# A change to a kernel

A Trainium2 kernel in raw Bass. Each change is traced through the code before it is run; then its result is given, and at the end why.

## The inputs

From the reference program:

~~~python
kernel_name = 'mk_lm_tower_d1_tok_ids2048_r4_351864'
~~~

The reference program's inputs, by name, type and shape:

~~~text
x: int32 [1, 2048]
L0_tok_emb_table: float32 [128, 512]
L0_tok_norm_weight: float32 [512]
L0_tok_proj_weight: float32 [512, 512]
L0_attn_Wq: float32 [16, 512, 32]
L0_attn_bq: float32 [16, 32]
L0_attn_Wk: float32 [16, 512, 32]
L0_attn_bk: float32 [16, 32]
L0_attn_Wv: float32 [16, 512, 32]
L0_attn_bv: float32 [16, 32]
L0_attn_Wo: float32 [512, 512]
L0_attn_bo: float32 [512]
L0_ffn_gate_w: float32 [512, 8]
L0_ffn_up_w: float32 [512, 2048]
L0_ffn_down_w: float32 [2048, 512]
L0_ffn_expert_weight: float32 [512, 512]
L0_ffn_ln_gamma: float32 [512]
L0_ffn_ln_beta: float32 [512]
~~~

## The kernel

This version passes the check below. Parts that the changes do not touch are left out, as marked.

~~~python
import concourse.bass as bass
from concourse import mybir
# ... lines 3 to 8 stand in the diff
AX = mybir.AxisListType
ABSMAX = bass.bass_isa.ReduceOp.absmax
P = 128
SEQ = 2048
DM = 512
KC = DM // P
HEADS = 16
HD = DM // HEADS
INTER = 2048
IC = INTER // P
NEXP = 8
GT = 512
GROUPS = SEQ // GT
TILES = GT // P
HQ = HEADS // 4
UNITS = HQ * TILES
UBUF = 4
RING = 3
EXPERT_BANK = (0, 1, 0, 0)
TOP = 14
# ... lines 29 to 36 stand in the diff
EPS_RMS = 1e-6
EPS_LN = 1e-5
def tower(nc, ids_col, emb, norm_w, proj_t, wq, wk, wv, bq, bk, bv, wo, bo, up, down, expert, gate, gamma, beta, out):
    ctx = ExitStack()
    with ctx:
        def sb(name, shape, dt):
            return ctx.enter_context(nc.sbuf_tensor(name, shape, dt))
        def sem(name):
            return ctx.enter_context(nc.semaphore(name))
        wo_hl = sb("wo_hl", [P, 2, KC, DM], F16)
        up_hl = sb("up_hl", [P, 2, KC, INTER], F16)
        ex_hl = sb("ex_hl", [P, 2, KC, DM], F16)
        dn_hl = sb("dn_hl", [P, 2, IC, DM], F16)
        gt_hl = sb("gt_hl", [P, 2, KC, NEXP], F16)
        sc_hl = sb("sc_hl", [P, 2, HEADS, P], F16)
        tk_hl = sb("tk_hl", [P, 2, DM], F16)
        oht = sb("oht", [P, SEQ], F16)
        lnc = sb("lnc", [P, SEQ // P, P], F32)
        val = sb("val", [P, DM], F32)
# ... lines 56 to 58 left out
        rawu = sb("rawu", [P, KC * INTER], F32)
        tokr = rawu[:, 0:1024].rearrange("p (b n) -> p b n", b=2)
        xrow = rawu[:, 1024:2048].rearrange("p (b n) -> p b n", b=2)
        h1 = rawu[:, 2048:4096].rearrange("p (j n) -> p j n", j=TILES)
        h1b = rawu[:, 4096:6144].rearrange("p (j n) -> p j n", j=TILES)
        xt_hl = rawu[:, 6144:8192].bitcast(F16).rearrange("p (a k t) -> p a k t", a=2, k=KC)
        rawd = sb("rawd", [P, IC * DM], F32)
        relu = rawd[:, 0:1024].rearrange("p (b n) -> p b n", b=2)
        sqr = rawd[:, 1024:2048].rearrange("p (b n) -> p b n", b=2)
        y = rawd[:, 2048:4096].rearrange("p (j n) -> p j n", j=TILES)
        fin = rawd[:, 4096:5120].rearrange("p (b n) -> p b n", b=2)
        sq_hl = rawd[:, 5120:5120 + RING * DM].bitcast(F16).rearrange("p (b a n) -> p b a n", b=RING, a=2)
        gam = rawd[:, 5120 + RING * DM:5120 + RING * DM + DM]
        bet = rawd[:, 5120 + RING * DM + DM:5120 + RING * DM + 2 * DM]
        raww = yt_hl[:, :, :, :].rearrange("p a k n -> p (a k n)").bitcast(F32).rearrange("p (k n) -> p k n", k=KC)
        rawe = probT[:, 1]
        probT0 = probT[:, 0].rearrange("p h t -> p (h t)").rearrange("p (b h t) -> p b h t", b=UBUF, h=4)
        wflat = dn_hl[:, :, :, :].rearrange("p a k n -> p (a k n)").bitcast(F32).rearrange("p (w k n) -> p w k n", w=4, k=KC)
        pj_sb, wq_sb, wk_sb, wv_sb = (wflat[:, i] for i in range(4))
        exf = ex_hl[:, :, :, :].rearrange("p a k n -> p (a k n)")
# ... lines 79 to 83 left out
        row = pflat[:, 0:DM]
        nrm = pflat[:, DM:2 * DM]
        colT = pflat[:, 2 * DM:3 * DM].rearrange("p (k v) -> p k v", k=KC)
        kT = pflat[:, 3 * DM:4 * DM].rearrange("p (k v) -> p k v", k=KC)
        tok = sb("tok", [P, DM], F32)
        sflat = sc_hl[:, :, :, :].rearrange("p a h v -> p (a h v)").bitcast(F32)
        bo_sb = sflat[:, 0:DM]
        qT = sflat[:, 2 * DM:3 * DM].rearrange("p (k v) -> p k v", k=KC)
# ... lines 92 to 97 stand in the diff
        lnb = sb("lnb", [P, 2], F32)
        idc = sb("idc", [P, SEQ // P], F32)
        tmpc2 = sb("tmpc2", [P, SEQ // P], F32)
        tmpc = sb("tmpc", [P, SEQ // P], F32)
# ... lines 102 to 109 stand in the diff
        inv = sb("inv", [P, 8], F32)
        scl = sb("scl", [P, 8], F32)
        kap = sb("kap", [P, 4], F32)
        stat = sb("stat", [P, 2, 8], F32)
        bn0 = sb("bn0", [P, 6], F32)
# ... lines 115 to 121 stand in the diff
        nmax = sb("nmax", [P, UBUF, 4], F32)
        rsum = sb("rsum", [P, UBUF, 4], F32)
        rinv = sb("rinv", [P, UBUF, 4], F32)
        bnx = sb("bnx", [P, TILES, 6], F32)
        mvx = sb("mvx", [P, TILES, 2], F32)
        vex = sb("vex", [P, TILES], F32)
# ... lines 128 to 135 left out
        SC, TK, VL, WO, EX, GA, UP, DN = range(8)
        KO, KE, KY = range(3)
        bank = [ctx.enter_context(nc.psum_tensor(f"bank{i}", [P, 512], F32)) for i in range(8)]
        psY, psU, psS, psT = bank[0:4], bank[4:6], bank[6], bank[7]
        def alone_bank(u):
            return psU[0] if u == UNITS - 1 else psU[1]
        count_bank = bank[0:3] + [psS]
        ld = {n: sem("ld_" + n) for n in ("idc", "emb", "nw", "proj", "wq", "wk", "wv", "bqk", "bv", "bo",
                                          "wo", "up0", "up1", "up2", "up3", "gate", "ex", "dn", "gam")}
        s_iota, s_pool0, s_dve, s_act = sem("s_iota"), sem("s_pool0"), sem("s_dve"), sem("s_act")
        s_ohr, s_cnt, s_lnraw, s_unseen, s_lnc = (sem(n) for n in ("s_ohr", "s_cnt", "s_lnraw", "s_unseen", "s_lnc"))
# ... lines 147 to 153 stand in the diff
            "s_whi", "s_wlo", "s_uphi", "s_uplo", "s_dnhi", "s_dnlo"))
        s_scored, s_added, s_max, s_exp, s_rec, s_norm, s_trn, s_pt = (sem(n) for n in (
            "s_scored", "s_added", "s_max", "s_exp", "s_rec", "s_norm", "s_trn", "s_pt"))
        s_pv, s_yh, s_yl = sem("s_pv"), sem("s_yh"), sem("s_yl")
        s_tg, s_wo, s_tokr, s_h1, s_bn, s_agg, s_ve, s_rs, s_x, s_xt, s_xh, s_xl, s_h1b = (sem(n) for n in (
            "s_tg", "s_wo", "s_tokr", "s_h1", "s_bn", "s_agg", "s_ve", "s_rs", "s_x", "s_xt", "s_xh", "s_xl", "s_h1b"))
        s_gate, s_top, s_rout, s_up, s_relu, s_sq, s_sh, s_sl, s_dn, s_ex, s_moe = (sem(n) for n in (
            "s_gate", "s_top", "s_rout", "s_up", "s_relu", "s_sq", "s_sh", "s_sl", "s_dn", "s_ex", "s_moe"))
        s_dt, s_yev, s_bny, s_aggy, s_vey, s_rsy, s_nb, s_zn, s_zg, s_fin, s_last = (sem(n) for n in (
            "s_dt", "s_yev", "s_bny", "s_aggy", "s_vey", "s_rsy", "s_nb", "s_zn", "s_zg", "s_fin", "s_last"))
        s_out = [sem("s_out0"), sem("s_out1")]
        def need(eng, s, value):
            if isinstance(value, int) and value <= 0:
                return
            eng.wait_ge(s, value)
        def bc(ap, n, dt_shape):
            return ap.unsqueeze(1).broadcast_to(dt_shape)
        block = ctx.enter_context(nc.Block())
        @block.sync
        def _(sp):
            for b in range(2):
                sp.sem_inc(s_out[b], 16)
            def load(dst, src, name):
                sp.dma_start(dst, src).then_inc(ld[name], 16)
# ... lines 178 to 181 left out
            for k in range(2):
                load(rawu[:, k * INTER:(k + 1) * INTER], up[k * P:(k + 1) * P, :], f"up{k}")
# ... lines 184 to 188 left out
            for k in range(2, KC):
                load(rawu[:, k * INTER:(k + 1) * INTER], up[k * P:(k + 1) * P, :], f"up{k}")
            load(wv_sb, wv.rearrange("(k p) n -> p k n", p=P), "wv")
            load(bv_sb, bv.partition_broadcast(P), "bv")
            load(raww, wo.rearrange("(k p) n -> p k n", p=P), "wo")
            load(rawe, expert.rearrange("(k p) n -> p k n", p=P), "ex")
            load(rawg[:, :, :], gate.rearrange("(k p) n -> p k n", p=P), "gate")
            load(rawd[:, :].rearrange("p (k n) -> p k n", k=IC), down.rearrange("(k p) n -> p k n", p=P), "dn")
# ... lines 197 to 201 left out
            with sp.Fori(0, GROUPS - 1) as g:
# ... lines 203 to 205 left out
            for j, done, count in ((0, s_fin, (GROUPS - 1) * TILES + 1), (2, s_last, 1),
                                   (1, s_fin, (GROUPS - 1) * TILES + 2), (3, s_last, 2)):
                sp.wait_ge(done, count)
                store(j, GROUPS - 1, h1[:, j])
            for b in range(2):
                sp.wait_ge(s_out[b], 16 * (GROUPS * TILES // 2 + 1))
        @block.gpsimd
        def _(pool):
            nc.gpsimd.iota(iota_vi, [[1, P]], base=0, channel_multiplier=0).then_inc(s_iota, 1)
            nc.gpsimd.memset(half[:, :], -0.5).then_inc(s_pool0, 1)
            nc.gpsimd.memset(root[:, :], 0.5).then_inc(s_pool0, 1)
            nc.gpsimd.memset(ident[:, :], 0.0).then_inc(s_pool0, 1)
# ... lines 218 to 222 left out
            for m in (ident[:, :], identh):
# ... lines 224 to 227 left out
            def rsqrt(dst, src, n):
                return nc.gpsimd.tensor_tensor(dst, src, half[:, 0:n], ALU.pow)
            def all_largest(dst, src, n):
                pool.wait_ge(s_mx, n)
                nc.gpsimd.partition_all_reduce(dst, src, P, ABSMAX).then_inc(s_am, 1)
# ... lines 233 to 238 left out
            nc.gpsimd.tensor_tensor(ohr_sum[:, 0], tiles[0], tiles[1], ALU.add).then_inc(s_tsum, 1)
            pool.wait_ge(s_tsum, 1)
            nc.gpsimd.tensor_tensor(ohr_sum[:, 1], ohr_sum[:, 0], tiles[2], ALU.add).then_inc(s_tsum, 1)
            token_norm(1)
            token_norm(2)
            all_largest(am[:, UP:UP + 1], mx[:, UP:UP + 1], 1)
            all_largest(am[:, SC:TK + 1], mx[:, SC:TK + 1], 2)
            def up_low(k):
                raw = rawu[:, k * INTER:(k + 1) * INTER]
                pool.wait_ge(s_uphi, k + 1)
                if k >= UP_SCALED:
                    nc.gpsimd.tensor_tensor(raw, raw, scl[:, UP:UP + 1].broadcast_to([P, INTER]), ALU.mult).then_inc(s_upsc, 1)
                    pool.wait_ge(s_upsc, k - UP_SCALED + 1)
                nc.gpsimd.tensor_tensor(up_hl[:, 1, k], raw, up_hl[:, 0, k], ALU.subtract).then_inc(s_uplo, 1)
            up_low(0)
            up_low(1)
            pool.wait_ge(s_mx, 3)
# ... lines 256 to 292 stand in the diff
            pool.wait_ge(s_whi, 2)
            raw, high, low = (w.rearrange("p k n -> p (k n)") for w in (rawe, ex_hl[:, 0], ex_hl[:, 1]))
            nc.gpsimd.tensor_tensor(raw, raw, scl[:, EX:EX + 1].broadcast_to([P, KC * DM]), ALU.mult).then_inc(s_exsc, 1)
            pool.wait_ge(s_exsc, 1)
            nc.gpsimd.tensor_tensor(low, raw, high, ALU.subtract).then_inc(s_exsc, 1)
            def shared_norm(pair, g):
# ... lines 299 to 303 left out
            def row_plus_beta(j, g):
                nc.gpsimd.tensor_tensor(h1b[:, j], h1[:, j], bet, ALU.add).then_inc(s_h1b, 1)
            def finish(j, g):
# ... lines 307 to 310 left out
                nc.gpsimd.tensor_tensor(fin[:, j % 2], y[:, j], h1b[:, j], ALU.add).then_inc(s_fin, 1)
            pool.wait_ge(ld["gam"], 32)
# ... lines 313 to 315 left out
            with pool.Fori(0, GROUPS - 1) as g:
# ... lines 317 to 325 left out
            before = 2 * (GROUPS - 1)
            tiles = (GROUPS - 1) * TILES
# ... lines 328 to 337 left out
            def last_sum(j):
                pool.wait_ge(s_zg, tiles + j + 1)
                nc.gpsimd.tensor_tensor(h1[:, j], y[:, j], h1b[:, j], ALU.add).then_inc(s_fin, 1)
# ... lines 341 to 349 left out
        def _(act):
            def copy(dst, src, scale=None):
                if scale is None:
                    return nc.scalar.copy(dst, src)
                return nc.scalar.activation(dst, src, ACT.Copy, scale=scale)
            act.wait_ge(s_rowT, 1)
            copy(colT, psS[:, :]).then_inc(s_colT, 1)
            act.wait_ge(s_proj, 1)
            copy(tok[:, :], psT[:, :]).then_inc(s_psb, 1)
            def ln_counts(b):
                act.wait_ge(s_cnt, b + 1)
                nc.scalar.activation(lnc[:, 4 * b:4 * b + 4, :].rearrange("p j v -> p (j v)"), count_bank[b][:, :], ACT.Ln,
                                     bias=lnb[:, 0:1]).then_inc(s_lnraw, 1)
            def push_down(b):
                act.wait_ge(s_lnraw, b + 1)
                nc.scalar.activation(unseen[:, b], lnc[:, 4 * b:4 * b + 4, :].rearrange("p j v -> p (j v)"), ACT.Relu,
                                     bias=lnb[:, 1:2], scale=-UNSEEN).then_inc(s_unseen, 1)
            ln_counts(0)
            ln_counts(1)
            for b in range(2):
                act.wait_ge(s_ohT, b + 1)
                copy(oht[:, b * 1024:(b + 1) * 1024], psU[b][:, :].bitcast(F16)).then_inc(s_oht, 1)
            push_down(0)
            act.wait_ge(s_rowT, 2)
            copy(colT, psS[:, :]).then_inc(s_colT, 1)
            ln_counts(2)
            push_down(1)
            push_down(2)
# ... lines 378 to 387 stand in the diff
                if k >= UP_SCALED:
                    last.then_inc(s_uphi, 1)
            def up_scaled(k):
                raw = rawu[:, k * INTER:(k + 1) * INTER]
                copy(raw, raw, scl[:, UP:UP + 1]).then_inc(s_uphi, 1)
            up_high(0)
            up_scaled(0)
            act.wait_ge(s_scl, 2)
            for j in range(4):
# ... lines 397 to 413 stand in the diff
                act.wait_ge(s_max, g * UNITS + u + 1)
                for h in range(4):
                    last = nc.scalar.activation(prob[:, u % UBUF, h, :], prob[:, u % UBUF, h, :], ACT.Exp,
                                                bias=nmax[:, u % UBUF, h:h + 1], accum_out=rsum[:, u % UBUF, h:h + 1])
                last.then_inc(s_exp, 1)
            def evac_probs_alone(u):
                act.wait_ge(s_trn, u + 1)
                copy(probT0[:, u % UBUF], alone_bank(u)[:, :].rearrange("p (h t) -> p h t", h=4)).then_inc(s_pt, 1)
            def evac_y_alone(j):
                act.wait_ge(s_pv, j + 1)
                act.wait_ge(s_wlo, 1)
                copy(yt_hl[:, 0, :, j * P:(j + 1) * P], (psT, psY[3])[j % 2][:, :].rearrange("p (q t) -> p q t", q=HQ)).then_inc(s_yh, 1)
            def evac_probs(u, g):
                q, j = u // TILES, u % TILES
                ps = psT
                act.wait_ge(s_trn, g * UNITS + u + 1)
                if u == TILES:
                    act.wait_ge(s_exsc, 2)
                if q >= 2 and j == 0:
                    act.wait_ge(s_pv, g * HQ + q - 1)
                copy(probT[:, q % 2, :, j * P:(j + 1) * P],
                     ps[:, :].rearrange("p (h t) -> p h t", h=4)).then_inc(s_pt, 1)
            def evac_y(q, g):
                act.wait_ge(s_pv, g * HQ + q + 1)
                copy(yt_hl[:, 0, q], psT[:, :]).then_inc(s_yh, 1)
            def token_rows(j, g, ps=psS):
# ... lines 440 to 442 left out
                copy(tokr[:, j % 2], ps[:, :], inv[:, TK:TK + 1]).then_inc(s_tokr, 1)
            def split_x(j, g, ps):
                act.wait_ge(s_xt, g * TILES + j + 1)
                copy(xt_hl[:, 0, :, j * P:(j + 1) * P],
                     ps[:, :].rearrange("p (k t) -> p k t", k=KC)).then_inc(s_xh, 1)
            def square(i, g):
                act.wait_ge(s_up, g * IC + i + 1)
                nc.scalar.activation(relu[:, i % 2], psU[i % 2][:, :], ACT.Relu,
                                     scale=2.0 ** -(XSHIFT + RSHIFT)).then_inc(s_relu, 1)
                act.wait_ge(s_relu, g * IC + i + 1)
                if i >= 2:
                    act.wait_ge(s_sl, g * IC + i - 1)
                nc.scalar.activation(sqr[:, i % 2], relu[:, i % 2], ACT.Square).then_inc(s_sq, 1)
                act.wait_ge(s_sq, g * IC + i + 1)
                if i >= RING:
                    act.wait_ge(s_dn, g * (IC - 1) + i - RING + 1)
                copy(sq_hl[:, i % RING, 0], sqr[:, i % 2]).then_inc(s_sh, 1)
            def norm_rows(j):
                nc.scalar.activation(y[:, j], y[:, j], ACT.Identity, scale=rsy[:, j:j + 1],
# ... lines 462 to 467 left out
            for u in range(UNITS):
# ... lines 469 to 472 left out
                if step == 0 and j >= 0:
                    evac_y_alone(j)
                if step == 1 and j >= 1:
                    act.wait_ge(s_uplo, KC)
                    split_x(j - 1, 0, psU[0])
# ... lines 478 to 498 stand in the diff
            split_x(TILES - 1, 0, psU[0])
            act.wait_ge(s_dnlo, 4)
            square(0, 0)
            with act.Fori(0, GROUPS - 1) as g:
                for i in range(IC):
# ... lines 504 to 524 left out
            for i in range(1, IC):
                square(i, GROUPS - 1)
            for j in range(2):
                act.wait_ge(s_nb, 2 * (GROUPS - 1) + j + 1)
                norm_rows(j)
        @block.vector
        def _(dve):
# ... lines 532 to 538 left out
            def wrap(ids_i, f, t):
                link(nc.vector.tensor_scalar(t, ids_i, 0.0, float(P), ALU.is_lt, ALU.mult))
                link(nc.vector.tensor_tensor(f, ids_i, t, ALU.add))
                link(nc.vector.tensor_scalar(f, f, float(P - 1), 0.0, ALU.min, ALU.max))
            def scales(a, b, n):
                dve.wait_ge(s_am, n)
                link(nc.vector.tensor_scalar(p2[:, a:b], am[:, a:b], 2.0 ** -100, 2.0 ** 100, ALU.max, ALU.min))
# ... lines 546 to 548 left out
                link(nc.vector.tensor_scalar(scl[:, a:b].bitcast(I32), p2[:, a:b].bitcast(I32), 0x7F800000, None,
                                             ALU.bitwise_xor))
                link(nc.vector.tensor_scalar(scl[:, a:b], scl[:, a:b], 2.0 ** (TOP - 1), None, ALU.mult))
                nc.vector.tensor_scalar(p2[:, a:b], scl[:, a:b], 1.0, None, ALU.mult).then_inc(s_scl, 1)
            def low(dst, src, high, col, s_high, s_low, n):
                dve.wait_ge(s_high, n)
                nc.vector.scalar_tensor_tensor(dst, src, scl[:, col:col + 1], high, ALU.mult,
# ... lines 556 to 558 left out
            dve.wait_ge(ld["idc"], 16)
            wrap(idc[:, :].bitcast(I32), tmpc2[:, :], tmpc[:, :])
            dve.wait_ge(ld["emb"], 16)
            link(nc.vector.tensor_tensor_reduce(out=tok[:, :], in0=row, in1=row, scale=1.0, scalar=0.0, op0=ALU.mult,
                                                op1=ALU.add, accum_out=stat[:, 0, 3:4]))
            nc.vector.tensor_scalar(stat[:, 0, 0:1], stat[:, 0, 3:4], 1.0 / DM, EPS_RMS, ALU.mult,
                                    ALU.add).then_inc(s_var0, 1)
            dve.wait_ge(ld["nw"], 16)
            dve.wait_ge(s_rs0, 1)
            nc.vector.scalar_tensor_tensor(row, row, stat[:, 1, 0:1], nrm, ALU.mult, ALU.mult).then_inc(s_row, 1)
            nc.vector.tensor_tensor(ohr, iota_v.unsqueeze(1).broadcast_to([P, SEQ // P, P]),
                                    tmpc2[:, :].unsqueeze(2).broadcast_to([P, SEQ // P, P]), ALU.is_equal).then_inc(s_ohr, 1)
            def up_largest(k):
                dve.wait_ge(ld[f"up{k}"], 16)
                link(nc.vector.tensor_reduce(mxs[:, k:k + 1], rawu[:, k * INTER:(k + 1) * INTER], AX.X, ALU.max,
# ... lines 574 to 576 left out
            link(nc.vector.tensor_tensor_reduce(out=nrm, in0=tok[:, :], in1=tok[:, :], scale=1.0, scalar=0.0,
                                                op0=ALU.mult, op1=ALU.add, accum_out=stat[:, 0, 3:4]))
            nc.vector.tensor_scalar(stat[:, 0, 1:2], stat[:, 0, 3:4], 1.0 / DM, EPS_RMS, ALU.mult,
                                    ALU.add).then_inc(s_var0, 1)
# ... lines 581 to 584 left out
            nc.vector.tensor_scalar(stat[:, 0, 2:3], stat[:, 0, 5:6], EPS_LN, None, ALU.add).then_inc(s_var0, 1)
# ... lines 586 to 588 left out
            dve.wait_ge(ld["bo"], 16)
            dve.wait_ge(s_row, 2)
            link(nc.vector.tensor_tensor(tok[:, :], tok[:, :], bo_sb, ALU.add))
# ... lines 592 to 598 left out
            dve.wait_ge(ld["bqk"], 32)
            dve.wait_ge(s_qkv, 1)
            for m in range(KC):
                last = nc.vector.tensor_scalar(qT[:, m], psU[0][:, m * P:(m + 1) * P], bqk[:, 0, m:m + 1], float(HD) ** -0.5,
                                               ALU.add, ALU.mult)
            last.then_inc(s_qk, 1)
            up_largest(2)
            dve.wait_ge(s_qkv, 2)
            for m in range(KC):
                last = nc.vector.tensor_scalar(kT[:, m], psU[1][:, m * P:(m + 1) * P], bqk[:, 1, m:m + 1], None, ALU.add)
            last.then_inc(s_qk, 1)
            up_largest(3)
            largest(UP, mxs[:, :], AX.X).then_inc(s_mx, 1)
            dve.wait_ge(s_mx, 1)
            scales(UP, UP + 1, 1)
# ... lines 614 to 619 left out
            dve.wait_ge(ld["bv"], 16)
            nc.vector.tensor_tensor(val[:, :], psT[:, :], bv_sb, ALU.add).then_inc(s_vsum, 1)
            dve.wait_ge(ld["gate"], 16)
            link(largest(GA, rawg[:, :, :], AX.XY))
            for j in range(4):
                low(sc_hl[:, 1].rearrange("p (c j) v -> p c j v", j=4)[:, :, j, :],
                    bank[j][:, :].rearrange("p (c v) -> p c v", v=P),
# ... lines 627 to 642 stand in the diff
            def undo_factors(which):
                if which == KO:
                    link(nc.vector.tensor_scalar(kap[:, KO:KO + 1], inv[:, VL:VL + 1], inv[:, WO:WO + 1], None, ALU.mult))
                    return
                link(nc.vector.tensor_scalar(kap[:, KE:KE + 1], inv[:, GA:GA + 1], inv[:, EX:EX + 1],
                                             2.0 ** (-2 * XSHIFT), ALU.mult, ALU.mult))
# ... lines 649 to 660 stand in the diff
                if tile is None:
                    tile = g * TILES + u % TILES
                dve.wait_ge(s_scored, g * UNITS + u + 1)
                need(dve, s_trn, g * UNITS + u + 1 - UBUF)
                nc.vector.scalar_tensor_tensor(
                    prob[:, u % UBUF], ps[:, :].rearrange("p (h v) -> p h v", h=4), inv[:, SC:SC + 1],
                    lnc[:, bass.ds(tile, 1), :].broadcast_to([P, 4, P]), ALU.mult, ALU.add).then_inc(s_added, 1)
                dve.wait_ge(s_added, g * UNITS + u + 1)
                nc.vector.tensor_reduce(nmax[:, u % UBUF], prob[:, u % UBUF], AX.X, ALU.max, negate=True).then_inc(s_max, 1)
            def normalise(u, g):
# ... lines 671 to 673 left out
                nc.vector.tensor_tensor(prob[:, u % UBUF], prob[:, u % UBUF],
                                        rinv[:, u % UBUF].unsqueeze(2).broadcast_to([P, 4, P]), ALU.mult).then_inc(s_norm, 1)
            def low_y(q, g):
                dve.wait_ge(s_yh, g * HQ + q + 1)
                nc.vector.tensor_tensor(yt_hl[:, 1, q], psT[:, :], yt_hl[:, 0, q], ALU.subtract).then_inc(s_yl, 1)
            def low_y_alone(j):
                dve.wait_ge(s_yh, j + 1)
                t = slice(j * P, (j + 1) * P)
                nc.vector.tensor_tensor(yt_hl[:, 1, :, t], (psT, psY[3])[j % 2][:, :].rearrange("p (q t) -> p q t", q=HQ),
                                        yt_hl[:, 0, :, t], ALU.subtract).then_inc(s_yl, 1)
            def residual(j, g, ps):
                dve.wait_ge(s_wo, g * TILES + j + 1)
                dve.wait_ge(s_tokr, g * TILES + j + 1)
                need(dve, s_h1b, g * TILES)
                nc.vector.scalar_tensor_tensor(h1[:, j], ps[:, :], kap[:, KO:KO + 1], tokr[:, j % 2], ALU.mult,
                                               ALU.add).then_inc(s_h1, 1)
# ... lines 690 to 695 left out
                nc.vector.tensor_scalar(vex[:, j:j + 1], mvx[:, j, 1:2], EPS_LN, 2.0 ** (-2 * XSHIFT), ALU.add,
# ... lines 697 to 703 left out
            def low_x(j, g, ps):
                dve.wait_ge(s_xh, g * TILES + j + 1)
                c = slice(j * P, (j + 1) * P)
                nc.vector.tensor_tensor(xt_hl[:, 1, :, c], ps[:, :].rearrange("p (k t) -> p k t", k=KC),
                                        xt_hl[:, 0, :, c], ALU.subtract).then_inc(s_xl, 1)
            def largest_logits(g):
                dve.wait_ge(s_gate, g + 1)
                carry_wait()
                for j in range(TILES):
                    last = nc.vector.max(top8[:, j], psS[:, j * NEXP:(j + 1) * NEXP])
                last.then_inc(s_top, 1)
            def routing(g):
                dve.wait_ge(s_top, g + 1)
                for j in range(TILES):
                    last = nc.vector.tensor_scalar(rout[:, j:j + 1], top8[:, j, 0:1], top8[:, j, 1:2], kap[:, KE:KE + 1],
                                                   ALU.add, ALU.mult)
                last.then_inc(s_rout, 1)
            def low_square(i, g):
                dve.wait_ge(s_sh, g * IC + i + 1)
                nc.vector.tensor_tensor(sq_hl[:, i % RING, 1], sqr[:, i % 2], sq_hl[:, i % RING, 0],
                                        ALU.subtract).then_inc(s_sl, 1)
            def expert_rows(j, g, ps=None):
# ... lines 726 to 729 left out
                nc.vector.tensor_scalar(y[:, j], (ps or psU[EXPERT_BANK[j]])[:, :], rout[:, j:j + 1], None, ALU.mult).then_inc(s_moe, 1)
            def shared_sum(j, g):
                dve.wait_ge(s_dt, g * TILES + j + 1)
                dve.wait_ge(s_moe, g * TILES + j + 1)
                nc.vector.scalar_tensor_tensor(y[:, j], psY[j][:, :], kap[:, KY:KY + 1], y[:, j], ALU.mult,
                                               ALU.add).then_inc(s_yev, 1)
# ... lines 736 to 741 left out
            def shared_norm(pair, g):
# ... lines 743 to 750 left out
                nc.vector.tensor_scalar(vey[:, c], mvy[:, c, 1], EPS_LN, None, ALU.add).then_inc(s_vey, 1)
            def last_rows(j, g):
# ... lines 753 to 757 left out
                nc.vector.tensor_scalar(vey[:, j:j + 1], mvy[:, j, 1:2], EPS_LN, None, ALU.add).then_inc(s_vey, 1)
            def last_scaled(j):
                link(nc.vector.scalar_tensor_tensor(y[:, j], y[:, j], mvy[:, j, 0:1], gam, ALU.subtract, ALU.mult))
            def last_sum(j, g):
                dve.wait_ge(s_rsy, 2 * g + j + 1)
                dve.wait_ge(s_h1b, g * TILES + j + 1)
                nc.vector.scalar_tensor_tensor(h1[:, j], y[:, j], rsy[:, j:j + 1], h1b[:, j], ALU.mult,
                                               ALU.add).then_inc(s_last, 1)
            for u in range(3):
                bias_and_max(u, 0, psY[u % 2], u // HQ)
            for u in range(UNITS):
# ... lines 769 to 772 left out
                if step == 0 and j >= 1:
                    layer_norm(j - 1, 0)
                if step == 1 and j >= 0:
                    low_y_alone(j)
                if step == 2 and j >= 1:
                    low_x(j - 1, 0, psU[0])
# ... lines 779 to 803 stand in the diff
                    dve.wait_ge(s_uplo, 2)
                    residual(j, 0, psY[2])
            low_y_alone(TILES - 1)
            residual(TILES - 2, 0, psY[2])
            undo_factors(KE)
            layer_norm(TILES - 2, 0)
            residual(TILES - 1, 0, psY[0])
            low_x(TILES - 2, 0, psU[0])
            layer_norm(TILES - 1, 0)
            low_x(TILES - 1, 0, psU[0])
            largest_logits(0)
            routing(0)
            with dve.Fori(0, GROUPS - 1) as g:
                for i in range(IC):
# ... lines 818 to 828 left out
                residual(0, g + 1, psT)
                shared_rows(0, g)
                residual(1, g + 1, psU[1])
                layer_norm(0, g + 1)
                shared_rows(1, g)
                residual(2, g + 1, psT)
# ... lines 835 to 838 left out
                residual(3, g + 1, psU[1])
# ... lines 840 to 851 left out
            for i in range(IC):
                low_square(i, GROUPS - 1)
                if i < TILES:
                    expert_rows(i, GROUPS - 1, psT)
            for j in range(TILES):
                last_rows(j, GROUPS - 1)
                if j >= 2:
                    last_scaled(j)
                if j == 3:
                    last_sum(2, GROUPS - 1)
                    last_sum(3, GROUPS - 1)
        @block.tensor
        def _(pe):
            mm = nc.tensor.matmul
            def split_product(dst, stat_hl, mov_hl, n, steps, start=True, stop=True):
                for k in range(steps):
                    for a, b in ((0, 0), (0, 1), (1, 0)):
                        last = mm(dst, stat_hl(a, k), mov_hl(b, k), start=start and k == 0 and a == b,
                                  stop=stop and k == steps - 1 and a == 1)
                return last
            def counts(b, dst):
                before = [ohr[:, i, :] for i in range(4)] if b == 1 else [] if b == 0 else [
                    ohr_sum[:, b - 2, i * P:(i + 1) * P] for i in range(4)]
                for j in range(4):
                    c = slice(j * P, (j + 1) * P)
                    earlier = before + [ohr[:, 4 * b + i, :] for i in range(j)]
                    for n, rows in enumerate(earlier):
                        mm(dst[:, c], ones[:, :], rows, start=n == 0, stop=False)
                    last = mm(dst[:, c], tri[:, :], ohr[:, 4 * b + j, :], start=not earlier, stop=True)
                last.then_inc(s_cnt, 1)
            def token_columns(n):
                pe.wait_ge(s_row, n + 1)
# ... lines 884 to 892 stand in the diff
            for k in range(KC):
                last = mm(psT[:, :], colT[:, k], pj_sb[:, k], start=k == 0, stop=k == KC - 1)
            last.then_inc(s_proj, 1)
            pe.wait_ge(s_ohr, 1)
            counts(0, bank[0])
            counts(1, bank[1])
            for j in range(SEQ // P):
                c = slice((j % 8) * P, (j % 8 + 1) * P)
                last = nc.tensor.transpose(psU[j // 8][:, :].bitcast(F16)[:, c], ohr[:, j, :], identh)
                if j % 8 == 7:
                    last.then_inc(s_ohT, 1)
            pe.wait_ge(s_tsum, 1)
# ... lines 905 to 908 left out
            for i, w in enumerate((wq_sb, wk_sb)):
                pe.wait_ge(ld["wq" if i == 0 else "wk"], 16)
                for m in range(KC):
                    for k in range(KC):
                        last = mm(psU[i][:, m * P:(m + 1) * P], w[:, k, m * P:(m + 1) * P], colT[:, k],
                                  start=k == 0, stop=k == KC - 1)
                last.then_inc(s_qkv, 1)
            pe.wait_ge(s_tsum, 2)
            counts(3, count_bank[3])
            pe.wait_ge(s_qk, 2)
            pe.wait_ge(s_lnraw, 3)
            for c in range(KC):
                for j in range(4):
                    r = slice(HD * j, HD * (j + 1))
                    last = mm(bank[j][:, c * P:(c + 1) * P], qT[r, c, :], kT[r, c, :], start=True, stop=True)
            last.then_inc(s_tab, 1)
            pe.wait_ge(ld["wv"], 16)
            for k in range(KC):
                last = mm(psT[:, :], colT[:, k], wv_sb[:, k], start=k == 0, stop=k == KC - 1)
            last.then_inc(s_qkv, 1)
            def table_rows(ps, t, q):
                for a in range(2):
                    last = mm(ps[:, :], oht[:, t], sc_hl[:, a, 4 * q:4 * q + 4, :].rearrange("p h v -> p (h v)"),
                              start=a == 0, stop=a == 1)
                last.then_inc(s_scored, 1)
            def score(u, g):
                q, j = u // TILES, u % TILES
                need(pe, s_added, g * UNITS + u)
                if u == 0:
                    need(pe, s_tokr, g * TILES)
                table_rows(psS, bass.ds(g * GT + j * P, P), q)
            def score_alone(u):
                j, q = u // HQ, u % HQ
                need(pe, s_added, u - 1)
                table_rows(psY[u % 2], slice(j * P, (j + 1) * P), q)
            def probs_transposed(ps, u):
                for h in range(4):
                    last = nc.tensor.transpose(ps[:, h * P:(h + 1) * P], prob[:, u % UBUF, h, :], ident[:, :])
                last.then_inc(s_trn, 1)
            def transpose_probs(u, g):
                pe.wait_ge(s_norm, g * UNITS + u + 1)
                need(pe, s_pt, g * UNITS + u)
                if u % TILES == 0 and u > 0:
                    pe.wait_ge(s_yl, g * HQ + u // TILES)
                if u == 0:
                    need(pe, s_h1, g * TILES)
                probs_transposed(psT, u)
# ... lines 956 to 985 left out
            def output_rows(j, ps, chunks):
                c = slice(j * P, (j + 1) * P)
                last = split_product(ps[:, :], lambda a, k: yt_hl[:, a, chunks[k], c], lambda b, k: wo_hl[:, b, chunks[k]],
                                     DM, len(chunks), start=chunks[0] == 0, stop=chunks[-1] == KC - 1)
                if chunks[-1] == KC - 1:
                    last.then_inc(s_wo, 1)
            def attention_out(j, g):
# ... lines 993 to 1002 left out
                output_rows(j, (psT, psU[1])[j % 2], (0, 1, 2, 3))
            def attention_out_alone(j, ps=psY[2], chunks=(0, 1)):
                need(pe, s_tokr, j)
                token_rows(j, 0)
                if ps is psY[2]:
                    need(pe, s_h1, j)
                pe.wait_ge(s_yl, j + 1)
                output_rows(j, ps, chunks)
            def transpose_rows(j, g, ps, bank_free):
                pe.wait_ge(s_x, g * TILES + j + 1)
                need(pe, *bank_free)
                for k in range(KC):
                    last = nc.tensor.transpose(ps[:, k * P:(k + 1) * P], xrow[:, j % 2, k * P:(k + 1) * P],
                                               ident[:, :])
                last.then_inc(s_xt, 1)
            def gate_logits(g):
                pe.wait_ge(s_tokr, (g + 1) * TILES)
                for j in range(TILES):
                    pe.wait_ge(s_xl, g * TILES + j + 1)
                    c = slice(j * P, (j + 1) * P)
                    last = split_product(psS[:, j * NEXP:(j + 1) * NEXP], lambda a, k: xt_hl[:, a, k, c],
                                         lambda b, k: gt_hl[:, b, k, :], NEXP, KC)
                last.then_inc(s_gate, 1)
            def up_chunk(i, g):
                if i >= 2:
                    pe.wait_ge(s_relu, g * IC + i - 1)
                c = slice(i * P, (i + 1) * P)
                split_product(psU[i % 2][:, :], lambda a, k: up_hl[:, a, k, c], lambda b, k: xt_hl[:, b, k, :], GT,
                              KC).then_inc(s_up, 1)
            def down_tile(j, i, g):
                c = slice(j * P, (j + 1) * P)
                return split_product(psY[j][:, :], lambda a, k: sq_hl[:, i % RING, a, c],
                                     lambda b, k: dn_hl[:, b, i], DM, 1, start=i == 0, stop=i == IC - 1)
            def down_chunk(i, g):
                pe.wait_ge(s_sl, g * IC + i + 1)
# ... lines 1038 to 1040 left out
            def expert_product(j, g, ps=None):
                if ps is not None:
                    pe.wait_ge(s_moe, g * TILES + j)
                elif j < 2:
                    pe.wait_ge(s_relu, g * IC + IC - 1 + j)
                else:
                    pe.wait_ge(s_moe, g * TILES + 2 * j - 3)
# ... lines 1048 to 1053 stand in the diff
            for u in range(UNITS):
# ... lines 1055 to 1060 stand in the diff
                        attend_alone(v)
                elif u > VAL_UNIT:
                    attend_alone(u - 1)
                j, step = u // HQ - 1, u % HQ
                if step == 0 and j >= 1:
                    transpose_rows(j - 1, 0, psU[0], (s_xl, j - 1))
# ... lines 1067 to 1073 left out
                if u == UNITS - 3:
                    attention_out_alone(TILES - 2, chunks=(0,))
                if u == UNITS - 2:
                    output_rows(TILES - 2, psY[2], (1,))
                if u == UNITS - 1:
                    output_rows(TILES - 2, psY[2], (2, 3))
            attend_alone(UNITS - 1)
            pe.wait_ge(s_added, UNITS)
# ... lines 1082 to 1087 stand in the diff
            pe.wait_ge(s_dnlo, 4)
            with pe.Fori(0, GROUPS - 1) as g:
                gate_logits(g)
                for i in range(IC):
                    up_chunk(i, g)
                    if i > TILES and i % TILES == 1:
# ... lines 1094 to 1100 left out
                pe.wait_ge(s_exsc, 2)
# ... lines 1102 to 1107 left out
                pe.wait_ge(s_sl, g * IC + IC)
                down_tile(0, IC - 1, g).then_inc(s_dt, 1)
                attention_out(1, g + 1)
                down_tile(1, IC - 1, g).then_inc(s_dt, 1)
                attention_out(2, g + 1)
                transpose_rows(0, g + 1, psY[0], (s_yev, g * TILES + 1))
                down_tile(2, IC - 1, g).then_inc(s_dt, 1)
# ... lines 1115 to 1119 left out
                down_tile(3, IC - 1, g).then_inc(s_dt, 1)
                pe.wait_ge(s_moe, g * TILES + 4)
            gate_logits(GROUPS - 1)
            for i in range(IC):
                up_chunk(i, GROUPS - 1)
                if i == 0:
                    pe.wait_ge(s_top, GROUPS)
                if i > 0:
                    down_chunk(i - 1, GROUPS - 1)
                if i < TILES:
                    expert_product(i, GROUPS - 1, psT)
            pe.wait_ge(s_sl, GROUPS * IC)
            for j in range(TILES):
                down_tile(j, IC - 1, GROUPS - 1).then_inc(s_dt, 1)
def kernel(x, L0_tok_emb_table, L0_tok_norm_weight, L0_tok_proj_weight, L0_attn_Wq, L0_attn_bq, L0_attn_Wk,
# ... lines 1135 to 1139 left out
    def heads_last(w):
        return np.asarray(w).transpose(1, 0, 2).reshape(DM, DM)
    def column(b):
        return np.asarray(b).reshape(KC, P).T
    given = {
# ... lines 1145 to 1147 left out
        "bv": np.asarray(L0_attn_bv).reshape(DM), "wo": L0_attn_Wo, "bo": L0_attn_bo, "up": L0_ffn_up_w,
# ... lines 1149 to 1161 left out
~~~

## The check

Each version is built for the chip and then run in the instruction-level simulator with its race detector on. The run must end, and the outputs must be finite and agree with the reference within bounds. A version can fail by a data race, a semaphore race, a deadlock, NaN or inf, wrong values, a read of memory that it has not written, or a refusal by the build. The simulator fills memory that was never written with NaN and refuses most reads of bytes that still belong to an earlier tile.

## Change 1, to the kernel above

~~~diff
--- before.py
+++ after.py
@@ -3,6 +3,7 @@
 from contextlib import ExitStack
 F32 = mybir.dt.float32
 F16 = mybir.dt.float16
+BF16 = mybir.dt.bfloat16
 I32 = mybir.dt.int32
 ALU = mybir.AluOpType
 ACT = mybir.ActivationFunctionType
@@ -29,8 +30,10 @@
 XSHIFT = 11
 RSHIFT = 17
 UP_SCALED = 1
-DN_BY_POOL = 2
 WARM_UP = 10
+KEEP_BUSY = 10
+DN_UNITS = (5, 6, 8, 9)
+EXPERT_UNIT = 11
 VAL_UNIT = 3
 TINY = 1e-18
 UNSEEN = 1e28
@@ -92,6 +95,7 @@
         iota_v = sflat[:, 3 * DM:3 * DM + P]
         iota_vi = sflat[:, 3 * DM + P:3 * DM + 2 * P].bitcast(I32)
         identh = sflat[:, 3 * DM + 2 * P:3 * DM + 2 * P + P // 2].bitcast(F16)
+        scrap = up_hl[:, 1, KC - 1].bitcast(F32).rearrange("p (b c v) -> p b c v", b=2, c=KC)
         ident = sb("ident", [P, P], F32)
         tri = sb("tri", [P, P], F16)
         ones = sb("ones", [P, P], F16)
@@ -102,8 +106,7 @@
         bqk = sb("bqk", [P, 2, KC], F32)
         rawg = sb("rawg", [P, KC, NEXP], F32)
         mxs = sb("mxs", [P, 4], F32)
-        ssq = sb("ssq", [P, 4], F32)
-        ams = sb("ams", [P, 4], F32)
+        ams = sb("ams", [P, 1], F32)
         mx = sb("mx", [P, 8], F32)
         am = sb("am", [P, 8], F32)
         p2 = sb("p2", [P, 8], F32)
@@ -115,7 +118,7 @@
         carrier = sb("carrier", [P, 1], F32)
         expt = sb("expt", [P, 1], F32)
         root = sb("root", [P, 4], F32)
-        ssw = sb("ssw", [P, 2], F32)
+        ssw = sb("ssw", [P, 3], F32)
         amw = sb("amw", [P, 2], F32)
         nmean = sb("nmean", [P, TILES], F32)
         half = sb("half", [P, TILES], F32)
@@ -147,7 +150,7 @@
         s_var0, s_rs0, s_row, s_rowT, s_colT, s_proj, s_psb = (sem(n) for n in (
             "s_var0", "s_rs0", "s_row", "s_rowT", "s_colT", "s_proj", "s_psb"))
         s_qkv, s_qk, s_tab, s_ohT, s_oht = sem("s_qkv"), sem("s_qk"), sem("s_tab"), sem("s_ohT"), sem("s_oht")
-        s_tsum, s_upsc, s_dnsc, s_dnraw, s_exsc, s_vsum, s_ssq, s_ams, s_ssw, s_amw = (sem(n) for n in ("s_tsum", "s_upsc", "s_dnsc", "s_dnraw", "s_exsc", "s_vsum", "s_ssq", "s_ams", "s_ssw", "s_amw"))
+        s_tsum, s_upsc, s_dnsc, s_gram, s_exsc, s_vsum, s_ssq, s_ams, s_ssw, s_amw = (sem(n) for n in ("s_tsum", "s_upsc", "s_dnsc", "s_gram", "s_exsc", "s_vsum", "s_ssq", "s_ams", "s_ssw", "s_amw"))
         s_mx, s_am, s_scl = sem("s_mx"), sem("s_am"), sem("s_scl")
         s_hi, s_lo, s_val = sem("s_hi"), sem("s_lo"), sem("s_val")
         s_whi, s_wlo, s_uphi, s_uplo, s_dnhi, s_dnlo = (sem(n) for n in (
@@ -256,37 +259,30 @@
             nc.gpsimd.partition_all_reduce(am[:, VL:VL + 1], mx[:, VL:VL + 1], P, ABSMAX).then_inc(s_amw, 1)
             nc.gpsimd.partition_all_reduce(am[:, GA:GA + 1], mx[:, GA:GA + 1], P, ABSMAX).then_inc(s_amw, 1)
             pool.wait_ge(s_ssw, 2)
-            nc.gpsimd.partition_all_reduce(amw[:, :], ssw[:, :], P, ABSMAX).then_inc(s_amw, 1)
+            nc.gpsimd.partition_all_reduce(amw[:, :], ssw[:, 0:2], P, ABSMAX).then_inc(s_amw, 1)
             pool.wait_ge(s_amw, 3)
             nc.gpsimd.tensor_tensor(am[:, WO:EX + 1], amw[:, :], root[:, 0:2], ALU.pow).then_inc(s_am, 1)
             up_low(2)
-            pool.wait_ge(s_ssq, 4)
-            nc.gpsimd.partition_all_reduce(ams[:, :], ssq[:, :], P, ABSMAX).then_inc(s_ams, 1)
+            pool.wait_ge(s_ssw, 3)
+            nc.gpsimd.partition_all_reduce(ams[:, :], ssw[:, 2:3], P, ABSMAX).then_inc(s_ams, 1)
             pool.wait_ge(s_ams, 1)
-            nc.gpsimd.tensor_tensor(ams[:, 0:2], ams[:, 0:2], ams[:, 2:4], ALU.add).then_inc(s_ams, 1)
-            pool.wait_ge(s_ams, 2)
-            nc.gpsimd.tensor_tensor(ams[:, 0:1], ams[:, 0:1], ams[:, 1:2], ALU.add).then_inc(s_ams, 1)
-            pool.wait_ge(s_ams, 3)
-            nc.gpsimd.tensor_tensor(am[:, DN:DN + 1], ams[:, 0:1], root[:, 0:1], ALU.pow).then_inc(s_am, 1)
+            nc.gpsimd.tensor_tensor(am[:, DN:DN + 1], ams[:, :], root[:, 0:1], ALU.pow).then_inc(s_am, 1)
             up_low(3)
             def down_low(k):
                 raw = rawd[:, k * 2048:(k + 1) * 2048]
                 pool.wait_ge(s_dnhi, k + 1)
-                if k != DN_BY_POOL:
-                    pool.wait_ge(s_dnraw, k + 1 - (k > DN_BY_POOL))
-                else:
-                    nc.gpsimd.tensor_tensor(raw, raw, scl[:, DN:DN + 1].broadcast_to([P, INTER]), ALU.mult).then_inc(s_dnsc, 1)
-                    pool.wait_ge(s_dnsc, 1)
+                nc.gpsimd.tensor_tensor(raw, raw, scl[:, DN:DN + 1].broadcast_to([P, INTER]), ALU.mult).then_inc(s_dnsc, 1)
+                pool.wait_ge(s_dnsc, k + 1)
                 nc.gpsimd.tensor_tensor(dn_hl[:, 1, 4 * k:4 * k + 4], raw.rearrange("p (k n) -> p k n", k=4),
                                         dn_hl[:, 0, 4 * k:4 * k + 4], ALU.subtract).then_inc(s_dnlo, 1)
             def row_norm(j, g):
                 pool.wait_ge(s_ve, g * TILES + j + 1)
                 rsqrt(rsx[:, j:j + 1], vex[:, j:j + 1], 1).then_inc(s_rs, 1)
+            down_low(0)
             row_norm(0, 0)
-            down_low(0)
             down_low(1)
+            down_low(2)
             row_norm(1, 0)
-            down_low(2)
             down_low(3)
             row_norm(2, 0)
             row_norm(3, 0)
@@ -378,10 +374,6 @@
             ln_counts(3)
             push_down(3)
             nc.scalar.activation(expt[:, :], half[:, 0:1], ACT.Exp)
-            def row_squares(n, w, l):
-                act.wait_ge(ld[l], 16)
-                nc.scalar.activation(up_hl[:, 1, 2 + n], w.rearrange("p k n -> p (k n)"), ACT.Square,
-                                     accum_out=ssw[:, n:n + 1]).then_inc(s_ssw, 1)
             def up_high(k):
                 act.wait_ge(s_scl, 1)
                 last = copy(up_hl[:, 0, k], rawu[:, k * INTER:(k + 1) * INTER], scl[:, UP:UP + 1])
@@ -397,17 +389,14 @@
                 copy(sc_hl[:, 0].rearrange("p (c j) v -> p c j v", j=4)[:, :, j, :],
                      bank[j][:, :].rearrange("p (c v) -> p c v", v=P), scl[:, SC:SC + 1]).then_inc(s_hi, 1)
             up_high(1)
-            def down_squares(k):
-                act.wait_ge(ld["dn"], 16)
-                nc.scalar.activation(dn_hl[:, 1, 4 * k:4 * k + 4].rearrange("p k n -> p (k n)"),
-                                     rawd[:, k * 2048:(k + 1) * 2048], ACT.Square,
-                                     accum_out=ssq[:, k:k + 1]).then_inc(s_ssq, 1)
-            def down_scaled(k):
-                raw = rawd[:, k * 2048:(k + 1) * 2048]
-                act.wait_ge(s_dnraw, k - (k > DN_BY_POOL))
-                copy(raw, raw, scl[:, DN:DN + 1]).then_inc(s_dnraw, 1)
+            def output_high():
+                act.wait_ge(s_scl, 3)
+                copy(wo_hl[:, 0], raww, scl[:, WO:WO + 1]).then_inc(s_whi, 1)
+            def expert_high():
+                act.wait_ge(s_vsum, 1)
+                copy(ex_hl[:, 0], rawe, scl[:, EX:EX + 1]).then_inc(s_whi, 1)
             def down_high(k):
-                act.wait_ge(s_dnhi, k)
+                act.wait_ge(s_scl, 4)
                 copy(dn_hl[:, 0, 4 * k:4 * k + 4].rearrange("p k n -> p (k n)"), rawd[:, k * 2048:(k + 1) * 2048],
                      scl[:, DN:DN + 1]).then_inc(s_dnhi, 1)
             def exps(u, g):
@@ -478,21 +467,16 @@
                 if step == 2 and j >= 0:
                     act.wait_ge(s_uplo, 1)
                     token_rows(j, 0)
-                if u == 0:
-                    row_squares(0, raww, "wo")
+                if u in (0, 3):
+                    up_high(2 + u // 3)
                 if u == 1:
-                    row_squares(1, rawe, "ex")
                     copy(tk_hl[:, 0], tok[:, :], scl[:, TK:TK + 1]).then_inc(s_hi, 1)
-                if 2 <= u < 6:
-                    down_squares(u - 2)
-                if u == 7:
-                    down_high(1)
-                if u == 8:
-                    down_scaled(1)
-                if u in (9, 10):
-                    down_high(u - 7)
-                if u == 13:
-                    down_scaled(3)
+                if u == 2:
+                    output_high()
+                if u in DN_UNITS:
+                    down_high(DN_UNITS.index(u))
+                if u == EXPERT_UNIT:
+                    expert_high()
             evac_y_alone(TILES - 1)
             token_rows(TILES - 1, 0)
             split_x(TILES - 2, 0, psU[0])
@@ -627,16 +611,8 @@
                     sc_hl[:, 0].rearrange("p (c j) v -> p c j v", j=4)[:, :, j, :], SC, s_hi, s_lo, j + 1)
             dve.wait_ge(s_vsum, 1)
             largest(VL, val[:, :], AX.X).then_inc(s_mx, 1)
-            def up_high(k):
-                dve.wait_ge(s_uphi, k)
-                nc.vector.tensor_scalar(up_hl[:, 0, k], rawu[:, k * INTER:(k + 1) * INTER], scl[:, UP:UP + 1], None,
-                                        ALU.mult).then_inc(s_uphi, 1)
-            def output_high():
-                nc.vector.tensor_scalar(wo_hl[:, 0], raww, scl[:, WO:WO + 1], None, ALU.mult).then_inc(s_whi, 1)
             def output_low():
                 low(wo_hl[:, 1], raww, wo_hl[:, 0], WO, s_whi, s_wlo, 1)
-            def expert_high():
-                nc.vector.tensor_scalar(ex_hl[:, 0], rawe, scl[:, EX:EX + 1], None, ALU.mult).then_inc(s_whi, 1)
             def gate_split():
                 nc.vector.tensor_scalar(gt_hl[:, 0], rawg[:, :, :], scl[:, GA:GA + 1], None, ALU.mult).then_inc(s_whi, 1)
                 low(gt_hl[:, 1], rawg[:, :, :], gt_hl[:, 0], GA, s_whi, s_wlo, 3)
@@ -649,12 +625,13 @@
                 link(nc.vector.tensor_scalar(kap[:, KY:KY + 1], inv[:, UP:UP + 1], 2.0 ** RSHIFT, None, ALU.mult))
                 link(nc.vector.tensor_scalar(kap[:, KY:KY + 1], kap[:, KY:KY + 1], kap[:, KY:KY + 1], inv[:, DN:DN + 1],
                                              ALU.mult, ALU.mult))
-            def down_high(k):
-                raw = rawd[:, k * 2048:(k + 1) * 2048].rearrange("p (k n) -> p k n", k=4)
-                nc.vector.tensor_scalar(dn_hl[:, 0, 4 * k:4 * k + 4], raw, scl[:, DN:DN + 1], None, ALU.mult).then_inc(s_dnhi, 1)
-            def down_scaled(k):
-                raw = rawd[:, k * 2048:(k + 1) * 2048]
-                nc.vector.tensor_scalar(raw, raw, scl[:, DN:DN + 1], None, ALU.mult).then_inc(s_dnraw, 1)
+            def column_squares(n, ps):
+                dve.wait_ge(s_gram, n + 1)
+                need(dve, s_ssw, n - 1)
+                nc.vector.tensor_tensor_reduce(out=scrap[:, n % 2], in0=ps[:, :].rearrange("p (c v) -> p c v", c=KC),
+                                               in1=ident[:, :].unsqueeze(1).broadcast_to([P, KC, P]), scale=1.0,
+                                               scalar=0.0, op0=ALU.mult, op1=ALU.add,
+                                               accum_out=ssw[:, n:n + 1]).then_inc(s_ssw, 1)
             def carry_wait():
                 nc.vector.tensor_copy(carrier[:, :], half[:, 0:1])
             def bias_and_max(u, g, ps=psS, tile=None):
@@ -779,25 +756,18 @@
                 if u in (0, 1, 2):
                     counts_done(u + 1)
                 if u == 0:
-                    up_high(2)
+                    column_squares(0, psU[0])
+                    column_squares(1, psS)
                 if u == 2:
                     scales(VL, GA + 1, 3)
                     nc.vector.tensor_scalar(val[:, :], val[:, :], scl[:, VL:VL + 1], None, ALU.mult).then_inc(s_val, 1)
                     undo_factors(KO)
                 if u == 3:
                     low(tk_hl[:, 1], tok[:, :], tk_hl[:, 0], TK, s_hi, s_lo, 5)
-                    output_high()
-                if u == 4:
                     output_low()
+                    column_squares(2, psU[0])
                 if u == 5:
-                    up_high(3)
-                if u == 6:
                     scales(DN, DN + 1, 4)
-                    down_high(0)
-                if u == 8:
-                    down_scaled(0)
-                if u == 11:
-                    expert_high()
                 if u == UNITS - 1:
                     gate_split()
                 if step == 3 and 0 <= j < TILES - 2:
@@ -884,9 +854,11 @@
                 for k in range(KC):
                     last = nc.tensor.transpose(psS[:, k * P:(k + 1) * P], row[:, k * P:(k + 1) * P], ident[:, :])
                 last.then_inc(s_rowT, 1)
+            def keep_busy(ps, n):
+                for i in range(n):
+                    mm(ps[:, 0:P], ident[:, :], ident[:, :], start=True, stop=True)
             pe.wait_ge(s_pool0, 10)
-            for i in range(WARM_UP):
-                mm(psT[:, 0:P], ident[:, :], ident[:, :], start=True, stop=True)
+            keep_busy(psT, WARM_UP)
             token_columns(0)
             pe.wait_ge(ld["proj"], 16)
             pe.wait_ge(s_colT, 1)
@@ -1048,6 +1020,20 @@
                 c = slice(j * P, (j + 1) * P)
                 split_product((ps or psU[EXPERT_BANK[j]])[:, :], lambda a, k: xt_hl[:, a, k, c], lambda b, k: ex_hl[:, b, k], DM,
                               KC).then_inc(s_ex, 1)
+            def gram(ps, raw, chunks, n, stop):
+                for c in range(KC):
+                    for k in chunks:
+                        w = raw[:, k * DM + c * P:k * DM + (c + 1) * P].bitcast(BF16).rearrange(
+                            "p (v two) -> p v two", two=2)[:, :, 1]
+                        last = mm(ps[:, c * P:(c + 1) * P], w, w, start=k == 0, stop=k == stop)
+                if chunks[-1] == stop:
+                    last.then_inc(s_gram, 1)
+            pe.wait_ge(ld["wo"], 16)
+            pe.wait_ge(s_qk, 2)
+            gram(psU[0], raww.rearrange("p k n -> p (k n)"), range(KC), 0, KC - 1)
+            pe.wait_ge(ld["ex"], 16)
+            pe.wait_ge(s_lnraw, GROUPS)
+            gram(psS, rawe.rearrange("p k n -> p (k n)"), range(KC), 1, KC - 1)
             pe.wait_ge(s_lo, 4)
             for u in range(3):
                 score_alone(u)
@@ -1055,6 +1041,10 @@
                 if u < UNITS - 3:
                     score_alone(u + 3)
                 transpose_probs_alone(u)
+                if u == 2:
+                    pe.wait_ge(ld["dn"], 16)
+                    pe.wait_ge(s_ssw, 1)
+                    gram(psU[0], rawd, range(IC), 2, IC - 1)
                 if u == VAL_UNIT:
                     pe.wait_ge(s_val, 1)
                     for v in range(u):
@@ -1082,6 +1072,7 @@
             attention_out_alone(TILES - 1, psY[0])
             output_rows(TILES - 1, psY[0], (2, 3))
             transpose_rows(TILES - 2, 0, psU[0], (s_pt, UNITS))
+            keep_busy(psU[1], KEEP_BUSY)
             transpose_rows(TILES - 1, 0, psU[0], (s_xl, TILES - 1))
             pe.wait_ge(s_wlo, 2)
             pe.wait_ge(s_uplo, KC)
~~~

### Trace

1. The diff, hunk by hunk.
- `BF16`; constants: `DN_BY_POOL` goes; `KEEP_BUSY`, `DN_UNITS = (5, 6, 8, 9)`, `EXPERT_UNIT = 11` arrive.
- `scrap`: fp32 view of `up_hl[:, 1, 3]`, as [P, 2, 4, 128].
- `ssq` removed, `ams` becomes [P, 1], `ssw` [P, 3].
- `s_dnraw` goes, `s_gram` arrives.
- Pool: the DN norm comes from `ssw[:, 2:3]`; `down_low` always scales on Pool; `down_low`/`row_norm` are reordered.
- ACT: square passes go; `output_high`, `expert_high`, `up_high(2)`, `up_high(3)`, `down_high(0)` arrive.
- DVE: those high halves go; `column_squares` reads psU[0], psS, psU[0]; `output_low` moves to unit 3.
- PE: `keep_busy`, and `gram` into psU[0], psS, psU[0].

2. Shapes. Is `scrap` the right size? 2048 fp16 are 1024 fp32 = 2·4·128. It closes. In `gram`, `raw[:, k*DM + c*P : ...]` holds 128 fp32; bitcast gives 256 bf16, and index 1 of each pair is the high half on a little-endian word. Both operands are [128, 128] at step 2, output 128 fp32 columns. For wo k runs 0..3, for down 0..15, so the offset ends at 15·512+512 = 8192, the width of `rawd`. Groups for c = 0, 1, 2, 3 run one after another in a bank. The Trainium skill's PSUM page says a starting matmul clears the bank's written bits but not data; each earlier group is finished by then, so its sums stay.

3. The value. The diagonal of w.T @ w is a column's sum of squares; `ident` keeps it, and the sum over c gives one number per partition. `partition_all_reduce` with absmax and power 0.5 bound the largest weight. Is truncation to bf16 dangerous? It loses under one percent of magnitude, while the scale is a power of two with `TOP` = 14 below fp16's range. Every weight lies in some diagonal entry. Elements per partition sum: 2048 for wo and expert, 8192 for down; the old sum over four partition maxima also spanned 8192. The scales stay ordinary.

4. DVE operand legality. `tensor_tensor_reduce` has one PSUM input and one SBUF input, both [P, 4, 128]; the second repeats `ident` with step 0. The PSUM page allows one PSUM tensor input. Output and accumulator are fp32 in SBUF.

5. `scrap` lifetime. n = 0 writes half 0, n = 1 half 1, n = 2 half 0 after `need(dve, s_ssw, 1)`. Who else writes `up_hl[:, 1, 3]`? `up_low(3)` on Pool, behind `pool.wait_ge(s_ssw, 3)`. Ordered. Whether an early buffer also lives there is in left-out lines; PE's one-hot reads end before `s_gram` 1 in PE order, and Pool's sums end before `s_tsum` 2, which PE awaits.

6. PSUM banks. gram 0 into psU[0]: the q read ended at `s_qk` 2, waited. gram 1 into psS: the last count read is `ln_counts(3)`, `s_lnraw` 4 = `GROUPS`, waited. gram 2 into psU[0]: waits `s_ssw` 1, the end of the first diagonal read. Does anything overwrite psS while `column_squares(1)` reads it? `token_rows` is next; before it PE needs `s_norm` for units after DVE's unit 0, and `column_squares(1)` precedes those on DVE. Next psU[0] writer is `transpose_rows(0, 0, ...)` at PE unit 8, whose `(s_xl, 0)` gives no wait. It does wait for `s_x` 1, which rests on `s_rs` 1, on `s_ve` 1, and is given by DVE's `layer_norm(0)` at unit 8, after `column_squares(2)` at unit 3. Closed. The unit transposes use psU[1] until the last unit.

7. `keep_busy(psU[1], 10)`: the last psU[1] reader is the evacuation of unit 14, and the transpose just before it waits `(s_pt, UNITS)` = 16. Later users start anew.

8. Loads. SP prints `wo`, `ex`, `gate`, `dn` with nothing between. DVE already waits for `gate` before the low halves that give `s_lo` 4, so PE's earlier waits for `wo` and `ex` cannot add a cycle. ACT no longer waits for loads: `output_high` rests on `s_scl` 3, from `s_am` 3, from `s_ssw` 2, from grams that waited. `down_high` rests on `s_scl` 4 and gram 2 likewise. `up_high` rests on `s_scl` 1, after all four `up_largest`.

9. Deadlock by hand. DVE unit 0 waits for `s_gram` 1, 2, issued before any score. DVE unit 2 waits `s_am` 3; Pool needs `s_ssw` 2. ACT unit 2 waits `s_scl` 3. DVE unit 3 `output_low` waits `s_whi` 1 from ACT unit 2, then `s_gram` 3 from PE unit 2, which needs `s_norm` 3 (DVE unit 2), `s_ssw` 1 and the load. Pool's `up_low(2)` needs `s_uphi` 3, ACT unit 0; then `s_ssw` 3, DVE unit 3; then `s_am` 4. DVE unit 5 sets `s_scl` 4, ACT unit 5 waits for it. The exact placing of `exps` is left out, but unit work stands ahead of the changed if-chain. `evac_y_alone(0)` at ACT unit 4 needs `s_wlo` 1, given at DVE unit 3.

10. Pool's new order. `down_low(0)` needs `s_dnhi` 1 at ACT unit 5 and precedes `row_norm(0)`, fed at DVE unit 7; ACT unit 5 needs nothing from it. `down_low(2)` needs ACT unit 8; the first ACT wait needing `row_norm(0)` is in unit 9. `row_norm(1)`, fed at DVE unit 11, follows without a cycle. `down_low(3)` needs ACT unit 9. `s_dnsc` counts 1..4 against `k + 1`; `s_dnlo` ends at 4. The in-place product on `rawd` follows ACT's read by `s_dnhi` and PE's gram through the `s_scl` chain.

11. Can `s_whi` be met by the wrong increment? It now has ACT increments 1 (unit 2) and 2 (unit 11), and DVE's `gate_split` as 3 at unit 15. Could gate come second, releasing Pool's wait for 2 early? DVE at unit 15 has normalised unit 15, whose exponentials follow `expert_high` on ACT; the PSUM page gives ScalarE a strict FIFO queue, and `s_exp` comes on completion. So 3 follows 2. `s_uphi` is raised by ACT alone: 1, 2, 3, 4.

12. Aliases. `evac_y_alone` overwrites `raww` after `s_wlo` 1 and `s_pv`, later than gram 0 in PE order. Pool rewrites `rawe` after `s_whi` 2, behind `expert_high` and gram 1. `expert_high` keeps a wait on `s_vsum`, past the projection reads.

13. Weighing. No fault was found. The riskiest new access is gram 2 into psU[0], between `column_squares(0)` and the later row transposes; `pe.wait_ge(s_ssw, 1)` closes the front and the `s_x` chain the rear. The remaining risk lies in left-out unit lines and early aliases. The forecast is a pass.

Verdict before the run: it passes the check (chance of passing: 85 in 100).

### Result

The version passed the check.

## Why change 1 passed

A near version failed with a data race:

~~~text
RaceCondition: Single-core race (core 0)
WRITE(up_hl) without proper synchronization with prior op WRITE(up_hl) which is DVE instruction #69, but this WRITE is only synchronized with DVE instructions through #66.
Prior Instruction I-1195 : DVE TENSOR_TENSOR_REDUCE wait:S[s_gram]>=1 out=[dt.float32@up_hl_set+7168:[[8192, 128], [1, 512]], dt.float32@ssw_set:[[3, 128], [1, 1]]] in=[dt.float32@bank4_set:[[512, 128], [1, 512]], dt.float32@ident_set:[[128, 128], [0, 4], [1, 128]], 0, 1] isa_opcode=175 verify=True op_name=TENSOR_TENSOR_REDUCE rd1_en=True subdim=0 shape=CustomDveShape.STT imm2=0.0 row=1 perf_max=0 stateful=False 
[cut]
~~~

From that version to this one:

~~~diff
--- before.py
+++ after.py
@@ -96,5 +96,5 @@
         iota_vi = sflat[:, 3 * DM + P:3 * DM + 2 * P].bitcast(I32)
         identh = sflat[:, 3 * DM + 2 * P:3 * DM + 2 * P + P // 2].bitcast(F16)
-        scrap = up_hl[:, 1, KC - 1].bitcast(F32)[:, 0:DM].rearrange("p (c v) -> p c v", c=KC)
+        scrap = up_hl[:, 1, KC - 1].bitcast(F32).rearrange("p (b c v) -> p b c v", b=2, c=KC)
         ident = sb("ident", [P, P], F32)
         tri = sb("tri", [P, P], F16)
@@ -628,5 +628,6 @@
             def column_squares(n, ps):
                 dve.wait_ge(s_gram, n + 1)
-                nc.vector.tensor_tensor_reduce(out=scrap, in0=ps[:, :].rearrange("p (c v) -> p c v", c=KC),
+                need(dve, s_ssw, n - 1)
+                nc.vector.tensor_tensor_reduce(out=scrap[:, n % 2], in0=ps[:, :].rearrange("p (c v) -> p c v", c=KC),
                                                in1=ident[:, :].unsqueeze(1).broadcast_to([P, KC, P]), scale=1.0,
                                                scalar=0.0, op0=ALU.mult, op1=ALU.add,
~~~

The version passes. The place where it could most easily have broken is the discarded product of `column_squares`. At DVE unit 0 the calls for n = 0 and n = 1 stand back to back, and no wait on a DVE semaphore lies between them.

`out=scrap[:, n % 2]` sends n = 0 to half 0 and n = 1 to half 1. `need(dve, s_ssw, n - 1)` gives no wait for either. For n = 2, which returns to half 0, it waits for `s_ssw` 1, the end of the n = 0 write. The sums go to separate columns, `ssw[:, n:n + 1]`.

The near version had one `scrap` and no such wait. Its message names as prior write the `TENSOR_TENSOR_REDUCE` waiting for `s_gram` 1, reading `bank4` (`psU[0]`), and writing 512 fp32 at `up_hl_set+7168`. That is n = 0: (4 + 3)·2048 fp16 elements are 7168 fp32. The second writer is not printed; it is likely n = 1, since the complaint is that it is synchronized with DVE only through #66, not #69.

The deciding rule comes from the message: overlapping writes need synchronization, between two DVE instructions too. The Trainium skill's Vector page warns only of same-engine read-after-write. No printed line reads `scrap`, so harm from the near version on a chip is unclear (not run).

The trace in hindsight. The forecast was right. Step 5 decided it: "n = 0 writes half 0, n = 1 half 1", with n = 2 behind `s_ssw` 1. Step 13 ranked `gram` 2 as riskiest, while the near version broke at `scrap`, which step 5 had already closed.

Left-out lines carry parts of several steps: early aliases in step 5, the placing of `token_rows` in step 6, the inside of `transpose_probs_alone` in steps 6 and 9, the placing of `exps` in step 9, and of `exps` and `normalise` in step 11. The pass settles these for the simulator only: no cycle, no race reported, and values within bounds with the truncated-weight norms.

To carry over. When a reduction is moved to an instruction that also writes an unwanted full-size output, check that scratch like any other buffer: back-to-back calls on one engine need separate halves, or a semaphore wait or an explicit drain before a half is written again.
